# A change to a kernel

A Trainium2 kernel in raw Bass. Each change is traced through the code before it is run; then its result is given, and at the end why.

## The inputs

From the reference program:

~~~python
kernel_name = 'mk_seq_postln_d1_jaxref_r4_0ffbc5'
_drawn_inputs = setup_inputs
def setup_inputs(seed: int=0):
    np.random.seed(seed)
    _w = jnp.asarray
    def _L0_attn_setup():
        import math
        import jax, jax.numpy as jnp
        import numpy as np
        NUM_HEAD = 16
        EMB = 512
        HEAD_DIM = EMB // NUM_HEAD
        B, T = (2, 512)
        def get_slopes(n):
            start = 2 ** (-2 ** (-(math.log2(n) - 3)))
            return np.array([start * start ** i for i in range(n)], dtype=np.float32)
        key = jax.random.key(seed)
        ks = jax.random.split(key, 5)
        x = jax.random.normal(ks[0], (B, T, EMB), jnp.float32)
        def w(k, scale=0.02):
            return jax.random.normal(k, (EMB, EMB), jnp.float32) * scale
        return {'x': x, 'Wq': w(ks[1]), 'bq': jnp.zeros((EMB,), jnp.float32), 'Wk': w(ks[2]), 'bk': jnp.zeros((EMB,), jnp.float32), 'Wv': w(ks[3]), 'bv': jnp.zeros((EMB,), jnp.float32), 'Wo': w(ks[4], scale=0.02 / math.sqrt(24)), 'bo': jnp.zeros((EMB,), jnp.float32)}
    _L0_attn_in = _L0_attn_setup()
    def _L0_ffn_setup():
        import jax, jax.numpy as jnp
        import numpy as np
        D_MODEL = 512
        D_FF = 2048
        N_EXPERTS = 4
        B, S = (2, 512)
        key = jax.random.key(seed)
        ks = jax.random.split(key, 6)
        scale = 0.02
        return {'hidden_states': jax.random.normal(ks[0], (B, S, D_MODEL), dtype=jnp.float32), 'Wr': jax.random.normal(ks[1], (D_MODEL, N_EXPERTS), dtype=jnp.float32) * scale, 'br': jnp.zeros((N_EXPERTS,), dtype=jnp.float32), 'Wg': jax.random.normal(ks[2], (N_EXPERTS, D_MODEL, D_FF), dtype=jnp.float32) * scale, 'Wu': jax.random.normal(ks[3], (N_EXPERTS, D_MODEL, D_FF), dtype=jnp.float32) * scale, 'Wd': jax.random.normal(ks[4], (N_EXPERTS, D_FF, D_MODEL), dtype=jnp.float32) * scale}
    _L0_ffn_in = _L0_ffn_setup()
    _d = {'L0_attn_x': _L0_attn_in['x'], 'L0_attn_Wq': _L0_attn_in['Wq'], 'L0_attn_bq': _L0_attn_in['bq'], 'L0_attn_Wk': _L0_attn_in['Wk'], 'L0_attn_bk': _L0_attn_in['bk'], 'L0_attn_Wv': _L0_attn_in['Wv'], 'L0_attn_bv': _L0_attn_in['bv'], 'L0_attn_Wo': _L0_attn_in['Wo'], 'L0_attn_bo': _L0_attn_in['bo'], 'L0_ffn_Wr': _L0_ffn_in['Wr'], 'L0_ffn_br': _L0_ffn_in['br'], 'L0_ffn_Wg': _L0_ffn_in['Wg'], 'L0_ffn_Wu': _L0_ffn_in['Wu'], 'L0_ffn_Wd': _L0_ffn_in['Wd']}
    _x0 = _d['L0_attn_x']
    _d['L0_attn_x'] = jax.random.normal(jax.random.fold_in(jax.random.key(seed), 1), (4, 512, 512), dtype=_x0.dtype)
    del _x0
    return _d
def setup_inputs(seed=0):
    import zlib
    import numpy as np
    out = dict(_drawn_inputs(seed))
    spreads = {'L0_attn_bq': (0.0, 0.8),
     'L0_attn_bk': (0.0, 0.8),
     'L0_attn_bv': (0.0, 0.8),
     'L0_attn_bo': (0.0, 0.1),
     'L0_ffn_br': (0.0, 0.394)}
    factors = {'L0_attn_Wq': 8.0, 'L0_attn_Wk': 8.0, 'L0_attn_Wv': 4.601, 'L0_attn_Wo': 3.733}
    for name, (base, spread) in spreads.items():
        noise = np.random.default_rng([zlib.crc32(name.encode()), seed]).standard_normal(out[name].shape)
        drawn = base * np.exp(spread * noise) if base else spread * noise
        out[name] = jnp.asarray(drawn.astype(out[name].dtype))
    for name, factor in factors.items():
        out[name] = (out[name] * factor).astype(out[name].dtype)
    return out
~~~

## The kernel

This version passes the check below. Parts that the changes do not touch are left out, as marked.

~~~python
import math
from collections import deque
from contextlib import ExitStack
import numpy as np
import concourse.bass as bass
from concourse import mybir
F32 = mybir.dt.float32
F32R = mybir.dt.float32r
I32 = mybir.dt.int32
U32 = mybir.dt.uint32
ALU = mybir.AluOpType
ACT = mybir.ActivationFunctionType
AX_X = mybir.AxisListType.X
P = 128
NB, SEQ, D = 4, 512, 512
NH = 16
HD = D // NH
GH = P // HD
KT = D // P
QT = SEQ // P
NG = NB * (NH // GH)
GPB = NH // GH
NT = NB * QT
NE, FF = 4, 2048
NS = NT + NE - 1
SW = NS + NS % 2
NC = FF // P
TRASH = 4096
EPS = 1e-5
MASKED = -1e30
NRS = 4
C_FULL, C_SLOT, C_TOKEN = 0, NT, NT + NS
C_QSCALE = C_TOKEN + NT
C_FIRST = C_QSCALE + KT
C_LANE = C_FIRST + SW + 1
N_SMALL = C_LANE + P
WK, WQ, WV, WO = range(4)
FIRST = {WK: P, WQ: P, WV: 2 * P, WO: D}
UNIT_TILES = ((3,), (0, 1), (2,))
UNITS = [(g, h, tiles) for g in range(NG) for h in range(GH) for tiles in UNIT_TILES]
U = len(UNITS)
PER_HEAD = len(UNIT_TILES)
PER_GROUP = GH * PER_HEAD
T0 = NT - QT
LAST = NB - 1
DONE = (GPB - 1) * GH
NUPS, LN_BUFS, NDS, NX = 2, 4, 4, 2
PAIRS = [tuple(s for s in (s0, s0 + 1) if s < NS) for s0 in range(0, NS, 2)]
NPAIR = len(PAIRS)
U_BANKS, T_BANKS, D_BANKS = (0, 1, 7), (2, 3), (4, 5, 6)
EQ, DIFF, EXPD, MAX, POS, TILES, TMP, W, FULL, PAST = range(10)
R_DIFF, R_HOT, R_LANE = 3, 10, 28
R_ROWS = R_LANE + QT + 1
R_SLOT = R_ROWS + 3
R_OUT = R_SLOT + 4
def columns(n, part):
    return slice(FIRST[n], D) if part else slice(0, FIRST[n])
def part_of(n, m):
    return 0 if (m + 1) * P <= FIRST[n] else 1
def spans(tiles):
    at = 0
    for i in tiles:
        yield i, at, (i + 1) * P
        at += (i + 1) * P
def slopes():
    start = 2 ** (-2 ** (-(math.log2(NH) - 3)))
    return [float(np.float32(start * start ** i)) for i in range(NH)]
def cost_of(job):
    kind, t = job[0], job[1]
    return {"xT": [53] * 4, "K": [213] * 12, "Q": [213] * 12, "V": [107] * 24, "bv_wo": [213] * 12,
            "OT": [53] * (3 if t // QT == LAST else 4), "OP": [213] * (9 if t // QT == LAST else 12),
            "x1t": [53] * 4, "logit": [107] * 8, "OT_last": [53] * 4, "OP_rest": [213] * 3}[kind]
class Plan:
    def __init__(self):
        self.number, self.bank, self.before, self.act_number = {}, {}, {}, {}
        self.slices = {(u, half): [] for u in range(U) for half in range(2)}
        self.taken_at = {u: [] for u in range(U + 4)}
        self.moments_at = {}
        self.normal_at = {}
        self.flushed = {}
        self.used = {}
    def add(self, job, banks):
        n = len(self.number)
        self.number[job] = n + 1
        bank = n % banks
        self.bank[job] = bank
        self.before[job] = self.used.get(bank)
        self.used[bank] = job
        if job[0] not in ("bv_wo", "OP", "OP_rest", "logit"):
            self.act_number[job] = len(self.act_number) + 1
def row_jobs(b, n):
    kinds = ((0, "OT"), (1, "OP"), (3, "logit"), (2, "x1t"))
    return [(kind, b * QT + n - lag) for lag, kind in kinds if 0 <= n - lag < QT]
# ... lines 94 to 104 left out
    def needs(job):
        kind, t = job[0], job[1]
        if kind == "xT":
            return [("x", t)]
        if kind in ("K", "Q"):
            return [("read", "xT", t // GPB, k) for k in range(KT)]
        if kind == "V":
            return [("read", "xT", t * 2 // GPB, k) for k in range(KT)]
        if kind == "OT":
            return [("o", t // QT * NH + (DONE if t // QT == LAST else NH) - 1)]
        return {"OP": [("read", "OT", t)], "x1t": [("ln", t)], "logit": [("read", "x1t", t)], "bv_wo": []}[kind]
    def flush(u):
        nonlocal pending
        for job in pending:
            plan.taken_at[u].append(job)
            plan.flushed[job] = u
            ready.add(("read",) + job)
            if job[0] == "OP" and job[1] < T0:
                later.append(("moments", job[1]))
                later.append(("normal", job[1]))
        pending = []
# ... lines 126 to 145 left out
    def owed():
        return sum(c for _, c in left) + sum(sum(cost_of(j)) for j in queue)
# ... lines 148 to 206 left out
def build(nc, x, Wq, bq, Wk, bk, Wv, bv, Wo, bo, Wr, br, Wg, Wu, Wd,
          c_ident, c_dist, c_before, c_small, c_qscale, out):
    SLOPE = slopes()
    plan = make_plan()
    x1_dram = nc.dram_tensor("x1_scratch", (NT * P, D), F32, kind="Internal").ap()
    x_rows = x.rearrange("b (t p) d -> b p t d", p=P)
    out_rows = out.rearrange("b t d -> (b t) d")
    with ExitStack() as ctx:
        ctx.enter_context(nc.allow_non_contiguous_dma(reason="small vectors laid across partitions"))
        def semaphore(name):
            return ctx.enter_context(nc.semaphore(name))
        banks = [ctx.enter_context(nc.psum_tensor(f"bank{i}", [P, 512], F32)) for i in range(8)]
        side_banks = banks[6:8] + banks[0:4]
        class Map:
            def __init__(self, at):
                self.at = (at + 31) // 32 * 32
            def put(self, name, shape, dtype):
                t = nc.alloc_sbuf_tensor_at(name, shape, dtype, offset=self.at)
                self.at += (4 * int(np.prod(shape[1:])) + 31) // 32 * 32
                return t
        keep = Map(nc._sbuf_addr_for_side("left"))
        ident = keep.put("ident", [P, P], F32)
# ... lines 229 to 246 left out
        p1 = Map(keep.at)
# ... lines 248 to 251 left out
        w_lo.append(p1.put("w_lo3", [P, KT, D], F32R))
        dist = p1.put("dist", [P, SEQ], F32)
        late = Map(p1.at)
        lane_hot = late.put("lane_hot", [P, NT, P], F32R)
        inside = late.put("inside", [P, NT, SW + 1], F32)
        placed = late.put("placed", [P, NT, 3, SW], F32R)
        xT_hi = p1.put("xT_hi", [P, KT, SEQ], F32R)
        xT_lo = p1.put("xT_lo", [P, KT, SEQ], F32R)
        qk_hi = p1.put("qk_hi", [P, 2, SEQ], F32R)
        qk_lo = p1.put("qk_lo", [P, 2, SEQ], F32R)
        k_stack = p1.put("k_stack", [3 * HD, GH, SEQ], F32R)
        q_stack = p1.put("q_stack", [3 * HD, GH, SEQ], F32R)
        v = p1.put("v", [P, 2, QT, 2 * GH, 2 * HD], F32R)
        scores = p1.put("scores", [P, 2, SEQ], F32)
        probs = p1.put("probs", [P, 2, SEQ], F32)
        pT_hi = p1.put("pT_hi", [P, 2, SEQ], F32R)
        pT_lo = p1.put("pT_lo", [P, 2, SEQ], F32R)
        pvT = p1.put("pvT", [2 * HD, SEQ], F32)
        bo_row = p1.put("bo_row", [P, D], F32)
        pv_hi = p1.put("pv_hi", [P, 2, QT, HD], F32)
        pv_sum = p1.put("pv_sum", [P, 2, QT, HD], F32)
        bias_col = p1.put("bias_col", [P, 3, GPB], F32)
        wr = p1.put("wr", [P, KT, NE], F32)
        wr_split = p1.put("wr_split", [P, KT, 2, NE], F32R)
        br_row = p1.put("br_row", [P, NE], F32)
        neg_max = p1.put("neg_max", [P, 2, QT], F32)
        row_sum = p1.put("row_sum", [P, NRS, QT], F32)
        row_inv = p1.put("row_inv", [P, 2, QT], F32)
        before_r = p1.put("before_r", [P, P], F32R)
        ones_r = p1.put("ones_r", [P, P], F32R)
# ... lines 282 to 284 left out
        before = early.put("before", [P, P], F32)
        ones = early.put("ones", [P, P], F32)
        o_tok = p1.put("o_tok", [P, 2, QT, D], F32)
        oT_hi = p1.put("oT_hi", [P, 2, KT, P], F32R)
# ... lines 289 to 294 left out
        p2 = Map(keep.at)
        up_w = [[p2.put(f"up_{part}{k}", [P, NE, 2 * P], F32R) for k in range(KT)] for part in ("hi", "lo")]
        down_w = [p2.put(f"down_{part}", [P, NE, D], F32R) for part in ("hi", "lo")]
        assert p2.at <= after_kqv
        y = p2.put("y", [P, NS, D], F32)
# ... lines 300 to 307 left out
        s_x = [semaphore(f"x_loaded{i}") for i in range(2)]
        s_ident = semaphore("identity_loaded")
        s_const, s_const2 = semaphore("constants_loaded"), semaphore("late_constants_loaded")
        s_w = {(n, part): semaphore(f"w_loaded{n}{part}") for n in range(4) for part in range(1 if n == WO else 2)}
        s_x1 = [semaphore(f"x1_written{n}") for n in range(NX)]
        s_set = semaphore("constants_set")
        s_bq, s_wq = semaphore("bq_scaled"), semaphore("wq_scaled")
        s_wr_hi, s_wr = semaphore("wr_hi_done"), semaphore("wr_split")
        s_counting = semaphore("counting_matrices_set")
        s_whi, s_wlo = semaphore("w_hi_done"), semaphore("w_lo_done")
        s_wo_hi, s_wo = semaphore("wo_hi_done"), semaphore("wo_split")
        s_bv_hi, s_bv = semaphore("bv_hi_done"), semaphore("bv_split")
        s_xbo = semaphore("bias_added_to_x")
        s_stack = [semaphore(f"stacks_loaded{h}") for h in range(GH)]
        s_scores, s_biased, s_exp = semaphore("scores_done"), semaphore("biased_done"), semaphore("exp_done")
        s_pT, s_pThi, s_pTlo = semaphore("pT_done"), semaphore("pT_hi_done"), semaphore("pT_lo_done")
        s_pv, s_pvhi, s_pvsum = semaphore("pv_done"), semaphore("pv_hi_copied"), semaphore("pv_summed")
        s_o, s_pvT, s_back = semaphore("o_done"), semaphore("pvT_copied"), semaphore("values_transposed")
        s_inv = semaphore("row_inverse_done")
        s_side, s_side_act, s_side_dve = semaphore("side_done"), semaphore("side_hi_taken"), semaphore("side_taken")
        s_logit0 = semaphore("logit_half_added")
        s_st, s_mv, s_ln = semaphore("stats_done"), semaphore("moments_done"), semaphore("row_normalised")
        s_var, s_rstd = semaphore("variance_guarded"), semaphore("rstd_done")
        s_route = semaphore("routing_step")
        s_expd = semaphore("gate_exp_done")
        s_counts, s_rank, s_listed = semaphore("counts_done"), semaphore("ranks_done"), semaphore("slots_listed")
        s_placed = semaphore("weights_placed")
        s_upraw = [semaphore(f"up_raw_loaded{n}") for n in range(NUPS)]
        s_downraw = [semaphore(f"down_raw_loaded{n}") for n in range(NDS)]
        s_rows = [semaphore(f"rows_gathered{n}") for n in range(NPAIR)]
        s_uphi, s_uplo, s_uplo_dve = semaphore("up_hi"), semaphore("up_lo_by_pool"), semaphore("up_lo_by_dve")
        s_dhi, s_dlo = semaphore("down_hi"), semaphore("down_lo")
        s_xsT, s_xsThi, s_xsTlo = semaphore("xsT"), semaphore("xsT_hi_done"), semaphore("xsT_lo_done")
        s_up, s_silu, s_h = semaphore("up_products"), semaphore("silu_done"), semaphore("h_done")
        s_hT, s_hThi, s_hTlo = semaphore("hT_done"), semaphore("hT_hi_done"), semaphore("hT_lo_done")
        s_down, s_y = semaphore("down_products"), semaphore("y_added")
        s_fst, s_fmv, s_fln = semaphore("final_stats"), semaphore("final_moments"), semaphore("final_rows")
        s_fvar, s_frstd = semaphore("final_variance"), semaphore("final_rstd")
        s_out = [semaphore(f"out_written{n}") for n in range(LN_BUFS)]
        def done(*job):
            return plan.number[job]
        W_ORDER = [(WK, 0), (WQ, 0), (WV, 0), (WK, 1), (WQ, 1), (WV, 1)]
# ... lines 350 to 352 left out
        def stack_count(g):
            return 16 * 6 * (g + 1)
        def x_count(b):
            return 16 * (b // 2 + 1)
        def scores_count(g, h):
            return (g * GH + h + 1) * PER_HEAD
        def x1_count(t):
            return 16 * (t // NX + 1)
        def up_pool_count(c, e):
            return (c * NE + e + 1) * KT - c
        def residual(t):
            b, i = divmod(t, QT)
            return x_tok[:, (b + 1) % 2, i, :]
        def summed(t):
            return residual(t) if t >= T0 else res[:, t % 2, :]
        def x1_row(t):
            return residual(t) if t >= T0 else x1[:, t % NX, :]
        def o_heads(t):
            b = t // QT
            return b * NH + (DONE if b == LAST else NH)
        def rt(n):
            return route[:, n, :, :]
# ... lines 375 to 380 left out
        def sync(sp):
            def load_weight(n, part):
                cols = columns(n, part)
                w = {WK: Wk, WQ: Wq, WV: Wv, WO: Wo}[n]
                sp.dma_start(w_raw[:, n, :, cols],
                             w.rearrange("(k p) n -> p k n", p=P)[:, :, cols]).then_inc(s_w[n, part], 16)
            def load_x(b):
                sp.dma_start(x_tok[:, (b + 1) % 2, :, :], x_rows[b]).then_inc(s_x[b % 2], 16)
            def load_stacks(g, h):
                sp.wait_ge(s_side_dve, max(done("K", g), done("Q", g)))
                if g:
                    sp.wait_ge(s_scores, scores_count(g - 1, h))
                rows = slice(h * HD, (h + 1) * HD)
                for stack, n, parts in ((k_stack, WK, (qk_hi, qk_hi, qk_lo)), (q_stack, WQ, (qk_hi, qk_lo, qk_hi))):
                    for r, part in enumerate(parts):
                        sp.dma_start(stack[r * HD:(r + 1) * HD, h, :].bitcast(F32),
                                     part[rows, n, :].bitcast(F32)).then_inc(s_stack[h], 16)
            def store_x1(t):
                sp.wait_ge(s_ln, t + 1)
                sp.dma_start(x1_dram[t * P:(t + 1) * P, :], x1_row(t)).then_inc(s_x1[t % NX], 16)
            def load_up(c, e):
                n, idx = (c * NE + e) % NUPS, c * NE + e
                if idx >= NUPS:
                    pc, pe_ = divmod(idx - NUPS, NE)
                    sp.wait_ge(s_uphi, (idx - NUPS + 1) * KT)
                    sp.wait_ge(s_uplo, up_pool_count(pc, pe_))
                    if pc:
                        sp.wait_ge(s_uplo_dve, pc)
                cols = slice(c * P, (c + 1) * P)
                for half, W_ in enumerate((Wg, Wu)):
                    sp.dma_start(up_raw[:, n, :, half, :],
                                 W_[e].rearrange("(k p) f -> p k f", p=P)[:, :, cols]).then_inc(s_upraw[n], 16)
            def load_down(c, e):
                idx = c * NE + e
                if idx >= NDS:
                    sp.wait_ge(s_dhi, idx - NDS + 1)
                    sp.wait_ge(s_dlo, idx - NDS + 1)
                sp.dma_start(down_raw[:, idx % NDS, :],
                             Wd[e, c * P:(c + 1) * P, :]).then_inc(s_downraw[idx % NDS], 16)
            sp.dma_start(ident[:, :], c_ident).then_inc(s_ident, 16)
            load_x(0)
            for n in (WK, WQ, WV):
# ... lines 423 to 475 left out
        def tensor(pe):
            def products(bank_ap, st_hi, st_lo, mv_hi, mv_lo, tiles, i0, i1):
                steps = [(a, b, k) for k in tiles for a, b in ((st_hi, mv_hi), (st_lo, mv_hi), (st_hi, mv_lo))]
                for i in range(i0, min(i1, len(steps))):
                    a, b, k = steps[i]
                    mm = pe.matmul(bank_ap, a(k), b(k), start=(i == 0), stop=(i == len(steps) - 1))
                return mm
# ... lines 483 to 566 left out
            def unit_scores(u):
                g, h, tiles = UNITS[u]
                bank = banks[u % 2]
                if u % PER_HEAD == 0:
                    pe.wait_ge(s_stack[h], stack_count(g))
                if u >= 2:
                    pe.wait_ge(s_biased, u - 1)
                for i, at, width in spans(tiles):
                    mm = pe.matmul(bank[:, at:at + width], q_stack[:, h, i * P:(i + 1) * P], k_stack[:, h, 0:width],
                                   start=True, stop=True)
                mm.then_inc(s_scores, 1)
            def unit_transpose(u):
                blocks = sum(i + 1 for i in UNITS[u][2])
                bank = banks[2 + u % 2]
                pe.wait_ge(s_exp, u + 1)
                if u >= 2:
                    pe.wait_ge(s_pTlo, u - 1)
                for j in range(blocks):
                    mm = pe.transpose(bank[:, j * P:(j + 1) * P], probs[:, u % 2, j * P:(j + 1) * P], ident[:, :])
                mm.then_inc(s_pT, 1)
            def unit_values(u):
                g, h, tiles = UNITS[u]
                hd = g * GH + h
                bank = banks[4 + hd % 2]
                pe.wait_ge(s_pTlo, u + 1)
                if u % (2 * PER_GROUP) == 0:
                    pe.wait_ge(s_side_dve, done("V", g // 2, 1))
                if u % PER_HEAD == 0 and hd >= 2:
                    pe.wait_ge(s_pvsum, hd - 1)
                for i, at, _ in spans(tiles):
                    for j in range(i + 1):
                        for part in (pT_hi, pT_lo):
                            mm = pe.matmul(bank[0:2 * HD, i * P:(i + 1) * P], v[:, g // 2 % 2, j, g % 2 * GH + h, :],
                                           part[:, u % 2, at + j * P:at + (j + 1) * P],
                                           start=(j == 0 and part is pT_hi), stop=(j == i and part is pT_lo))
                mm.then_inc(s_pv, 1)
            def head_values(hd):
                bank = banks[4 + hd % 2]
                pe.wait_ge(s_pvT, hd + 1)
                for i in range(QT):
                    mm = pe.transpose(bank[:, i * 2 * HD:(i + 1) * 2 * HD], pvT[:, i * P:(i + 1) * P],
                                      ident[0:2 * HD, 0:2 * HD])
                mm.then_inc(s_back, 1)
            for job in list(plan.number)[0:KT + 4]:
                side(job, 0, len(cost_of(job)))
            for u in range(U + 3):
# ... lines 613 to 619 left out
                if u >= 3:
                    unit_values(u - 3)
                    if u >= 4 + PER_HEAD and (u - 4) % PER_HEAD == 0:
                        head_values((u - 4) // PER_HEAD - 1)
                if u < U:
                    for job, i0, i1 in plan.slices[u, 1]:
# ... lines 626 to 646 left out
            def split_rows(s):
                bank = banks[4 + s % 3]
                pe.wait_ge(s_rows[s // 2], 16 * len(PAIRS[s // 2]))
                if s >= 3:
                    pe.wait_ge(s_xsTlo, s - 2)
                for k in range(KT):
                    mm = pe.transpose(bank[:, k * P:(k + 1) * P], y[:, s, k * P:(k + 1) * P], ident[:, :])
                mm.then_inc(s_xsT, 1)
            def up_pair(c, pr):
                idx = c * NPAIR + pr
# ... lines 657 to 681 left out
            def transpose_pair(c, pr):
                idx = c * NPAIR + pr
                bank = banks[T_BANKS[idx % 2]]
                pe.wait_ge(s_h, idx + 1)
                if idx >= 2:
                    pe.wait_ge(s_hTlo, idx - 1)
                for n in range(len(PAIRS[pr])):
                    mm = pe.transpose(bank[:, n * P:(n + 1) * P], h_tok[:, idx % 2, n, :], ident[:, :])
                mm.then_inc(s_hT, 1)
# ... lines 691 to 713 left out
        def scalar(act):
            def split_weight(n, part):
                cols = columns(n, part)
                if n == WQ:
                    act.wait_ge(s_wq, part + 1)
                else:
                    act.wait_ge(s_w[n, part], 16)
                act.activation(w_hi[n][:, :, cols], w_raw[:, n, :, cols], ACT.Copy).then_inc(s_whi, 1)
            def take(job):
                if job not in plan.act_number:
                    return
                kind, t = job[0], job[1]
                bank = side_banks[plan.bank[job]]
                act.wait_ge(s_side, plan.number[job])
                if kind == "xT":
                    if t:
                        act.wait_ge(s_side, max(done("K", t * GPB - 1), done("Q", t * GPB - 1), done("V", t * GPB // 2 - 1, 1)))
                    hi = act.activation(xT_hi[:, job[2], :], bank[:, :], ACT.Copy)
                elif kind in ("K", "Q"):
                    n, m = {"K": WK, "Q": WQ}[kind], t % GPB
                    if t == 0:
                        act.wait_ge(s_const, 16 * 5)
                        act.wait_ge(s_bq, 1)
                    else:
                        for h in range(GH):
                            act.wait_ge(s_stack[h], stack_count(t - 1))
                    hi = act.activation(qk_hi[:, n, :], bank[:, :], ACT.Identity, bias=bias_col[:, n, m:m + 1])
                elif kind == "V":
                    j = slice(2 * job[2], 2 * job[2] + 2)
                    if t >= 2:
                        act.wait_ge(s_pv, (2 * t - 2) * PER_GROUP)
                    hi = act.activation(v[:, t % 2, j, :, 0:HD],
                                        bank[:, :].rearrange("p (j h d) -> p j h d", j=2, h=2 * GH), ACT.Copy)
                elif kind == "OT":
                    n = (KT if t < T0 else KT - 1) * P
                    if t >= 2:
                        act.wait_ge(s_side, done("OP", t - 2))
                    hi = act.activation(oT_hi[:, t % 2, :, :].rearrange("p k n -> p (k n)")[:, 0:n], bank[:, 0:n], ACT.Copy)
                elif kind == "OT_last":
                    act.wait_ge(s_side, done("OP", NT - 1))
                    hi = act.activation(oT_hi[:, 0, :, :].rearrange("p k n -> p (k n)"), bank[:, :], ACT.Copy)
                else:
                    if t >= 2:
                        act.wait_ge(s_side, done("logit", t - 2))
                    hi = act.activation(x1T_hi[:, t % 2, :, :].rearrange("p k n -> p (k n)"), bank[:, :], ACT.Copy)
                hi.then_inc(s_side_act, 1)
            def unit_exp(u):
                g, h, tiles = UNITS[u]
                hd = g * GH + h
                act.wait_ge(s_biased, u + 1)
                if u >= 2:
                    act.wait_ge(s_pT, u - 1)
                if u % PER_HEAD == 0 and hd >= NRS:
                    act.wait_ge(s_inv, hd - NRS + 1)
                for i, at, width in spans(tiles):
                    ex = act.activation(probs[:, u % 2, at:at + width], scores[:, u % 2, at:at + width], ACT.Exp, scale=-1.0,
                                        bias=neg_max[:, u % 2, i:i + 1], accum_out=row_sum[:, hd % NRS, i:i + 1])
                ex.then_inc(s_exp, 1)
            def unit_transposed(u):
                blocks = sum(i + 1 for i in UNITS[u][2])
                act.wait_ge(s_pT, u + 1)
                if u >= 2:
                    act.wait_ge(s_pv, u - 1)
                act.activation(pT_hi[:, u % 2, 0:blocks * P], banks[2 + u % 2][:, 0:blocks * P], ACT.Copy).then_inc(s_pThi, 1)
            def head_copied(hd):
                act.wait_ge(s_pv, (hd + 1) * PER_HEAD)
                if hd >= 1:
                    act.wait_ge(s_back, hd)
                act.activation(pvT[:, :], banks[4 + hd % 2][0:2 * HD, :], ACT.Copy).then_inc(s_pvT, 1)
            def head_values(hd):
                parts = banks[4 + hd % 2][:, 0:QT * 2 * HD].rearrange("p (i s d) -> p i s d", i=QT, s=2)
                act.wait_ge(s_back, hd + 1)
                if hd >= 2:
                    act.wait_ge(s_pvsum, hd - 1)
                act.activation(pv_hi[:, hd % 2, :, :], parts[:, :, 0, :], ACT.Copy).then_inc(s_pvhi, 1)
            def split_up(c, e):
                idx = c * NE + e
                act.wait_ge(s_upraw[idx % NUPS], 32 * (idx // NUPS + 1))
                if c:
                    act.wait_ge(s_up, c * NPAIR)
                else:
                    act.wait_ge(s_side, kqv_done)
                for k in range(KT):
                    act.activation(up_w[0][k][:, e, :], up_raw[:, idx % NUPS, k, :, :].rearrange("p g f -> p (g f)"),
                                   ACT.Copy).then_inc(s_uphi, 1)
            for k in range(KT):
                take(("xT", 0, k))
# ... lines 801 to 833 left out
            def split_rows(s):
                act.wait_ge(s_xsT, s + 1)
                act.activation(xsT_hi[:, s, :, :].rearrange("p k n -> p (k n)"), banks[4 + s % 3][:, :],
                               ACT.Copy).then_inc(s_xsThi, 1)
            def split_down(c, e):
                idx = c * NE + e
                act.wait_ge(s_downraw[idx % NDS], 16 * (idx // NDS + 1))
                if c:
                    act.wait_ge(s_down, c * NS)
                act.activation(down_w[0][:, e, :], down_raw[:, idx % NDS, :], ACT.Copy).then_inc(s_dhi, 1)
            def gate_pair(c, pr):
                idx, m = c * NPAIR + pr, len(PAIRS[pr])
                gu = banks[U_BANKS[idx % 3]][:, 0:m * 2 * P].rearrange("p (s g f) -> p s g f", s=m, g=2)
                act.wait_ge(s_up, idx + 1)
                if idx >= 2:
                    act.wait_ge(s_h, idx - 1)
                act.activation(silu[:, idx % 2, 0:m, :], gu[:, :, 0, :], ACT.Silu).then_inc(s_silu, 1)
            def transposed_pair(c, pr):
                idx, m = c * NPAIR + pr, len(PAIRS[pr])
                act.wait_ge(s_hT, idx + 1)
                if c:
                    act.wait_ge(s_down, c * NS)
                act.activation(hT_hi[:, 2 * pr:2 * pr + m, :].rearrange("p s f -> p (s f)"),
                               banks[T_BANKS[idx % 2]][:, 0:m * P], ACT.Copy).then_inc(s_hThi, 1)
            for c in range(NC):
                for pr in range(NPAIR):
# ... lines 860 to 872 left out
        def vector(dve):
            def split_weight(n, part):
                cols = columns(n, part)
                dve.wait_ge(s_whi, w_count[n, part])
                dve.tensor_tensor(w_lo[n][:, :, cols], w_raw[:, n, :, cols], w_hi[n][:, :, cols].bitcast(F32),
                                  ALU.subtract).then_inc(s_wlo, 1)
            def take(job):
                kind, t = job[0], job[1]
                bank = side_banks[plan.bank[job]]
                if job in plan.act_number:
                    dve.wait_ge(s_side_act, plan.act_number[job])
                else:
                    dve.wait_ge(s_side, plan.number[job])
                if kind == "xT":
                    lo = dve.tensor_tensor(xT_lo[:, job[2], :], bank[:, :], xT_hi[:, job[2], :].bitcast(F32), ALU.subtract)
                elif kind in ("K", "Q"):
                    n, m = {"K": WK, "Q": WQ}[kind], t % GPB
                    lo = dve.scalar_tensor_tensor(qk_lo[:, n, :], bank[:, :], bias_col[:, n, m:m + 1],
                                                  qk_hi[:, n, :].bitcast(F32), ALU.add, ALU.subtract)
                elif kind == "V":
                    j = slice(2 * job[2], 2 * job[2] + 2)
                    lo = dve.tensor_tensor(v[:, t % 2, j, :, HD:2 * HD],
                                           bank[:, :].rearrange("p (j h d) -> p j h d", j=2, h=2 * GH),
                                           v[:, t % 2, j, :, 0:HD].bitcast(F32), ALU.subtract)
                elif kind == "bv_wo":
                    dve.wait_ge(s_const2, 16 * 5)
                    lo = dve.tensor_tensor(bo_row[:, :], bank[:, :], bo_row[:, :], ALU.add)
                elif kind in ("OT", "OT_last"):
                    n = (KT if kind == "OT_last" or t < T0 else KT - 1) * P
                    buf = 0 if kind == "OT_last" else t % 2
                    lo = dve.tensor_tensor(oT_lo[:, buf, :, :].rearrange("p k n -> p (k n)")[:, 0:n], bank[:, 0:n],
                                           oT_hi[:, buf, :, :].rearrange("p k n -> p (k n)")[:, 0:n].bitcast(F32), ALU.subtract)
                elif kind in ("OP", "OP_rest"):
                    dve.wait_ge(s_xbo, t // QT + 1)
                    if kind == "OP_rest":
                        dve.wait_ge(s_side_dve, done("OP", t))
                    elif 2 <= t < T0:
                        dve.wait_ge(s_ln, t - 1)
                    lo = dve.tensor_tensor(summed(t), bank[:, :], residual(t), ALU.add)
                elif kind == "x1t":
                    lo = dve.tensor_tensor(x1T_lo[:, t % 2, :, :].rearrange("p k n -> p (k n)"), bank[:, :],
                                           x1T_hi[:, t % 2, :, :].rearrange("p k n -> p (k n)").bitcast(F32), ALU.subtract)
                else:
                    dve.tensor_tensor(logits[:, t, :], bank[:, 0:NE], br_row[:, :], ALU.add).then_inc(s_logit0, 1)
                    dve.wait_ge(s_logit0, t + 1)
                    lo = dve.tensor_tensor(logits[:, t, :], bank[:, NE:2 * NE], logits[:, t, :], ALU.add)
                lo.then_inc(s_side_dve, 1)
            def moments(t):
                dve.wait_ge(s_side_dve, done("OP_rest" if t >= T0 else "OP", t))
                dve.bn_stats(stats[:, t % 2, :], summed(t)).then_inc(s_st, 1)
                dve.wait_ge(s_st, t + 1)
                dve.bn_aggr(mv[:, t % 2, :], stats[:, t % 2, :]).then_inc(s_mv, 1)
            def normalise(t):
                dve.wait_ge(s_rstd, t + 1)
                if NX <= t < T0:
                    dve.wait_ge(s_x1[t % NX], x1_count(t - NX))
                    dve.wait_ge(s_side, done("x1t", t - NX))
                dve.tensor_scalar(x1_row(t), summed(t), mv[:, t % 2, 0:1], rstd[:, t % 2, 1:2],
                                  ALU.subtract, ALU.mult).then_inc(s_ln, 1)
            def unit_biased(u):
# ... lines 933 to 936 left out
                if u >= 2:
                    dve.wait_ge(s_exp, u - 1)
                for i, at, width in spans(tiles):
                    bi = dve.tensor_tensor_reduce(
                        out=scores[:, u % 2, at:at + width], in0=banks[u % 2][:, at:at + width], in1=dist[:, SEQ - width:SEQ],
                        scale=-SLOPE[(g % GPB) * GH + h], scalar=3e38, op0=ALU.add, op1=ALU.min,
                        accum_out=neg_max[:, u % 2, i:i + 1])
                bi.then_inc(s_biased, 1)
            def unit_transposed(u):
                blocks = sum(i + 1 for i in UNITS[u][2])
                dve.wait_ge(s_pThi, u + 1)
                dve.tensor_tensor(pT_lo[:, u % 2, 0:blocks * P], banks[2 + u % 2][:, 0:blocks * P],
                                  pT_hi[:, u % 2, 0:blocks * P].bitcast(F32), ALU.subtract).then_inc(s_pTlo, 1)
            def head_values(hd):
                parts = banks[4 + hd % 2][:, 0:QT * 2 * HD].rearrange("p (i s d) -> p i s d", i=QT, s=2)
                dve.wait_ge(s_exp, (hd + 1) * PER_HEAD)
                if hd >= 2:
                    dve.wait_ge(s_o, hd - 1)
                dve.reciprocal(row_inv[:, hd % 2, :], row_sum[:, hd % NRS, :]).then_inc(s_inv, 1)
                dve.wait_ge(s_pvhi, hd + 1)
                dve.tensor_tensor(pv_sum[:, hd % 2, :, :], parts[:, :, 1, :], pv_hi[:, hd % 2, :, :],
                                  ALU.add).then_inc(s_pvsum, 1)
            for k in range(KT):
                take(("xT", 0, k))
# ... lines 961 to 970 left out
            for u in range(U + 3):
# ... lines 972 to 979 left out
                if 2 <= u < U + 2:
                    unit_transposed(u - 2)
                if u >= 4 + PER_HEAD and (u - 4) % PER_HEAD == 0:
                    head_values((u - 4) // PER_HEAD - 1)
            head_values(NB * NH - 1)
            for job in plan.after_loop + plan.tail[0:1]:
# ... lines 986 to 995 left out
            def step(instruction):
                steps[0] += 1
                instruction.then_inc(s_route, 1)
                dve.wait_ge(s_route, steps[0])
# ... lines 1000 to 1057 left out
            def split_rows(s):
                dve.wait_ge(s_xsThi, s + 1)
                dve.tensor_tensor(xsT_lo[:, s, :, :].rearrange("p k n -> p (k n)"), banks[4 + s % 3][:, :],
                                  xsT_hi[:, s, :, :].rearrange("p k n -> p (k n)").bitcast(F32),
                                  ALU.subtract).then_inc(s_xsTlo, 1)
            def split_down(c, e):
                idx = c * NE + e
                dve.wait_ge(s_dhi, idx + 1)
                dve.tensor_tensor(down_w[1][:, e, :], down_raw[:, idx % NDS, :], down_w[0][:, e, :].bitcast(F32),
                                  ALU.subtract).then_inc(s_dlo, 1)
            def gate_pair(c, pr):
                idx, m = c * NPAIR + pr, len(PAIRS[pr])
                gu = banks[U_BANKS[idx % 3]][:, 0:m * 2 * P].rearrange("p (s g f) -> p s g f", s=m, g=2)
                dve.wait_ge(s_silu, idx + 1)
                if idx >= 2:
                    dve.wait_ge(s_hT, idx - 1)
                for n, s in enumerate(PAIRS[pr]):
                    hh = dve.scalar_tensor_tensor(h_tok[:, idx % 2, n, :], gu[:, n, 1, :], row_weight[:, s:s + 1],
                                                  silu[:, idx % 2, n, :], ALU.mult, ALU.mult)
                hh.then_inc(s_h, 1)
            def transposed_pair(c, pr):
                idx, m = c * NPAIR + pr, len(PAIRS[pr])
                dve.wait_ge(s_hThi, idx + 1)
                dve.tensor_tensor(hT_lo[:, 2 * pr:2 * pr + m, :].rearrange("p s f -> p (s f)"),
                                  banks[T_BANKS[idx % 2]][:, 0:m * P],
                                  hT_hi[:, 2 * pr:2 * pr + m, :].rearrange("p s f -> p (s f)").bitcast(F32),
                                  ALU.subtract).then_inc(s_hTlo, 1)
            def add_down(c, s):
                idx = c * NS + s
                dve.wait_ge(s_down, idx + 1)
                if c:
                    dve.wait_ge(s_y, idx - NS + 1)
                dve.tensor_tensor(y[:, s, :], banks[D_BANKS[idx % 3]][:, :], y[:, s, :], ALU.add).then_inc(s_y, 1)
            def final_moments(s):
                dve.wait_ge(s_y, (NC - 1) * NS + s + 1)
                dve.bn_stats(stats[:, s % 2, :], y[:, s, :]).then_inc(s_fst, 1)
                dve.wait_ge(s_fst, s + 1)
                dve.bn_aggr(mv[:, s % 2, :], stats[:, s % 2, :]).then_inc(s_fmv, 1)
            def final_row(s):
                dve.wait_ge(s_frstd, s + 1)
                if s >= LN_BUFS:
                    dve.wait_ge(s_out[s % LN_BUFS], 16 * (s // LN_BUFS))
                else:
                    dve.wait_ge(s_uphi, NC * NE * KT)
                    dve.wait_ge(s_uplo, up_pool_count(NC - 1, NE - 1))
                dve.tensor_scalar(out_rows_sb[s % LN_BUFS][:, :], y[:, s, :], mv[:, s % 2, 0:1], rstd[:, s % 2, 1:2],
                                  ALU.subtract, ALU.mult).then_inc(s_fln, 1)
# ... lines 1105 to 1128 left out
        def gpsimd(pool):
            pool.memset(mhalf[:, :], -0.5)
            pool.memset(ones[:, :], 1.0)
            pool.memset(hot_pad[:, :, :].bitcast(F32), 0.0).then_inc(s_set, 1)
            pool.wait_ge(s_const, 16 * 5)
            pool.tensor_tensor(bias_col[:, 1, :], bias_col[:, 1, :], small[:, C_QSCALE:C_QSCALE + KT],
                               ALU.mult).then_inc(s_bq, 1)
            for part in range(2):
# ... lines 1137 to 1144 left out
            pool.tensor_tensor(wr_split[:, :, 1, :], wr[:, :, :], wr_split[:, :, 0, :].bitcast(F32),
                               ALU.subtract).then_inc(s_wr, 1)
            pool.wait_ge(s_set, 1)
            pool.tensor_copy(before_r[:, :], before[:, :])
            pool.tensor_copy(ones_r[:, :], ones[:, :]).then_inc(s_counting, 1)
            pool.wait_ge(s_w[WO, 0], 16)
            pool.tensor_copy(w_hi[WO][:, :, :], w_raw[:, WO, :, :]).then_inc(s_wo_hi, 1)
# ... lines 1152 to 1160 left out
            def add_bias_to_x(b):
                pool.wait_ge(s_side_dve, max(done("bv_wo", 0), xT_count[b]))
                for j in range(QT):
                    add = pool.tensor_tensor(x_tok[:, (b + 1) % 2, j, :], x_tok[:, (b + 1) % 2, j, :], bo_row[:, :], ALU.add)
                add.then_inc(s_xbo, 1)
            def inverse_deviation(t):
                pool.wait_ge(s_mv, t + 1)
                pool.tensor_scalar(rstd[:, t % 2, 0:1], mv[:, t % 2, 1:2], EPS, None, ALU.add).then_inc(s_var, 1)
                pool.wait_ge(s_var, t + 1)
                pool.tensor_tensor(rstd[:, t % 2, 1:2], rstd[:, t % 2, 0:1], mhalf[:, :], ALU.pow).then_inc(s_rstd, 1)
            def head_values(hd):
                g, h = divmod(hd, GH)
                b, m = divmod(g, GPB)
                if hd == 0:
                    pool.wait_ge(s_wo, 1)
                    pool.wait_ge(s_wlo, len(W_ORDER))
                pool.wait_ge(s_pvsum, hd + 1)
                if b >= 2 and g % GPB == 0 and h == 0:
                    pool.wait_ge(s_side, done("OT", (b - 2) * QT + QT - 1))
                pool.tensor_tensor(o_tok[:, b % 2, :, m * P + h * HD:m * P + (h + 1) * HD], pv_sum[:, hd % 2, :, :],
                                   row_inv[:, hd % 2, :].unsqueeze(2).to_broadcast([P, QT, HD]), ALU.mult).then_inc(s_o, 1)
            def split_up(c, e):
                idx = c * NE + e
                for k in range(KT):
                    if c and e == 0 and k == 0:
                        continue
                    pool.wait_ge(s_uphi, idx * KT + k + 1)
                    pool.tensor_tensor(up_w[1][k][:, e, :], up_raw[:, idx % NUPS, k, :, :].rearrange("p g f -> p (g f)"),
                                       up_w[0][k][:, e, :].bitcast(F32), ALU.subtract).then_inc(s_uplo, 1)
            for u in range(U + 3):
# ... lines 1191 to 1195 left out
                if u < U and g == NG - 1 and step in (1, 3):
                    split_up(0, step // 2)
                if u >= 4 + PER_HEAD and (u - 4) % PER_HEAD == 0:
                    head_values((u - 4) // PER_HEAD - 1)
                if u < U and step == PER_GROUP - 1 and g % GPB == GPB - 1 and g + 1 < NG:
                    add_bias_to_x(g // GPB + 1)
# ... lines 1202 to 1214 left out
            for t in range(NT - NX, NT):
                pool.wait_ge(s_x1[t % NX], x1_count(t))
            for s in range(NS):
                pool.indirect_dma_start(
                    out=y[:, s, :], out_offset=None, in_=x1_dram,
                    in_offset=bass.IndirectOffsetOnAxis(ap=row_token[:, s:s + 1].bitcast(U32), axis=0),
                    bounds_check=NT * P - 1, oob_is_err=False).then_inc(s_rows[s // 2], 16)
            def final_deviation(s):
                pool.wait_ge(s_fmv, s + 1)
                pool.tensor_scalar(rstd[:, s % 2, 0:1], mv[:, s % 2, 1:2], EPS, None, ALU.add).then_inc(s_fvar, 1)
                pool.wait_ge(s_fvar, s + 1)
                pool.tensor_tensor(rstd[:, s % 2, 1:2], rstd[:, s % 2, 0:1], mhalf[:, :], ALU.pow).then_inc(s_frstd, 1)
            def final_store(s):
                pool.wait_ge(s_fln, s + 1)
                pool.indirect_dma_start(
                    out=out_rows, out_offset=bass.IndirectOffsetOnAxis(ap=out_token[:, s:s + 1].bitcast(U32), axis=0),
                    in_=out_rows_sb[s % LN_BUFS][:, :], in_offset=None, bounds_check=NT * P - 1,
                    oob_is_err=False).then_inc(s_out[s % LN_BUFS], 16)
# ... lines 1233 to 1248 left out
_INS = ["x", "Wq", "bq", "Wk", "bk", "Wv", "bv", "Wo", "bo"]
_FFN = ["Wr", "br", "Wg", "Wu", "Wd"]
# ... lines 1251 to 1269 left out
def kernel(**inputs):
# ... lines 1271 to 1275 left out
    for name, a in named + list(constants().items()):
        a = np.ascontiguousarray(a)
        arrays[f"in_{name}_dram"] = a
        args.append(nc.dram_tensor(f"in_{name}_dram", a.shape, mybir.dt.from_np(a.dtype), kind="ExternalInput").ap())
    out = nc.dram_tensor("out_dram", (NB, SEQ, D), F32, kind="ExternalOutput").ap()
# ... lines 1281 to 1284 left out
~~~

## The check

Each version is built for the chip and then run in the instruction-level simulator with its race detector on. The run must end, and the outputs must be finite and agree with the reference within bounds. A version can fail by a data race, a semaphore race, a deadlock, NaN or inf, wrong values, a read of memory that it has not written, or a refusal by the build. The simulator fills memory that was never written with NaN and refuses most reads of bytes that still belong to an earlier tile.

## Change 1, to the kernel above

~~~diff
--- before.py
+++ after.py
@@ -26,9 +26,9 @@
 SW = NS + NS % 2
 NC = FF // P
 TRASH = 4096
+VW = 2 * HD + 1
 EPS = 1e-5
 MASKED = -1e30
-NRS = 4
 C_FULL, C_SLOT, C_TOKEN = 0, NT, NT + NS
 C_QSCALE = C_TOKEN + NT
 C_FIRST = C_QSCALE + KT
@@ -44,6 +44,7 @@
 T0 = NT - QT
 LAST = NB - 1
 DONE = (GPB - 1) * GH
+AHEAD = 6
 NUPS, LN_BUFS, NDS, NX = 2, 4, 4, 2
 PAIRS = [tuple(s for s in (s0, s0 + 1) if s < NS) for s0 in range(0, NS, 2)]
 NPAIR = len(PAIRS)
@@ -261,12 +262,12 @@
         qk_lo = p1.put("qk_lo", [P, 2, SEQ], F32R)
         k_stack = p1.put("k_stack", [3 * HD, GH, SEQ], F32R)
         q_stack = p1.put("q_stack", [3 * HD, GH, SEQ], F32R)
-        v = p1.put("v", [P, 2, QT, 2 * GH, 2 * HD], F32R)
+        v = p1.put("v", [P, 2, QT, 2 * GH, VW], F32R)
         scores = p1.put("scores", [P, 2, SEQ], F32)
         probs = p1.put("probs", [P, 2, SEQ], F32)
         pT_hi = p1.put("pT_hi", [P, 2, SEQ], F32R)
         pT_lo = p1.put("pT_lo", [P, 2, SEQ], F32R)
-        pvT = p1.put("pvT", [2 * HD, SEQ], F32)
+        pvT = p1.put("pvT", [VW, SEQ], F32)
         bo_row = p1.put("bo_row", [P, D], F32)
         pv_hi = p1.put("pv_hi", [P, 2, QT, HD], F32)
         pv_sum = p1.put("pv_sum", [P, 2, QT, HD], F32)
@@ -275,7 +276,6 @@
         wr_split = p1.put("wr_split", [P, KT, 2, NE], F32R)
         br_row = p1.put("br_row", [P, NE], F32)
         neg_max = p1.put("neg_max", [P, 2, QT], F32)
-        row_sum = p1.put("row_sum", [P, NRS, QT], F32)
         row_inv = p1.put("row_inv", [P, 2, QT], F32)
         before_r = p1.put("before_r", [P, P], F32R)
         ones_r = p1.put("ones_r", [P, P], F32R)
@@ -323,7 +323,7 @@
         s_pT, s_pThi, s_pTlo = semaphore("pT_done"), semaphore("pT_hi_done"), semaphore("pT_lo_done")
         s_pv, s_pvhi, s_pvsum = semaphore("pv_done"), semaphore("pv_hi_copied"), semaphore("pv_summed")
         s_o, s_pvT, s_back = semaphore("o_done"), semaphore("pvT_copied"), semaphore("values_transposed")
-        s_inv = semaphore("row_inverse_done")
+        s_inv, s_vones = semaphore("row_inverse_done"), semaphore("ones_column_set")
         s_side, s_side_act, s_side_dve = semaphore("side_done"), semaphore("side_hi_taken"), semaphore("side_taken")
         s_logit0 = semaphore("logit_half_added")
         s_st, s_mv, s_ln = semaphore("stats_done"), semaphore("moments_done"), semaphore("row_normalised")
@@ -591,12 +591,14 @@
                 pe.wait_ge(s_pTlo, u + 1)
                 if u % (2 * PER_GROUP) == 0:
                     pe.wait_ge(s_side_dve, done("V", g // 2, 1))
+                if u == 0:
+                    pe.wait_ge(s_vones, 2 * QT)
                 if u % PER_HEAD == 0 and hd >= 2:
                     pe.wait_ge(s_pvsum, hd - 1)
                 for i, at, _ in spans(tiles):
                     for j in range(i + 1):
                         for part in (pT_hi, pT_lo):
-                            mm = pe.matmul(bank[0:2 * HD, i * P:(i + 1) * P], v[:, g // 2 % 2, j, g % 2 * GH + h, :],
+                            mm = pe.matmul(bank[0:VW, i * P:(i + 1) * P], v[:, g // 2 % 2, j, g % 2 * GH + h, :],
                                            part[:, u % 2, at + j * P:at + (j + 1) * P],
                                            start=(j == 0 and part is pT_hi), stop=(j == i and part is pT_lo))
                 mm.then_inc(s_pv, 1)
@@ -604,8 +606,7 @@
                 bank = banks[4 + hd % 2]
                 pe.wait_ge(s_pvT, hd + 1)
                 for i in range(QT):
-                    mm = pe.transpose(bank[:, i * 2 * HD:(i + 1) * 2 * HD], pvT[:, i * P:(i + 1) * P],
-                                      ident[0:2 * HD, 0:2 * HD])
+                    mm = pe.transpose(bank[:, i * VW:(i + 1) * VW], pvT[:, i * P:(i + 1) * P], ident[0:VW, 0:VW])
                 mm.then_inc(s_back, 1)
             for job in list(plan.number)[0:KT + 4]:
                 side(job, 0, len(cost_of(job)))
@@ -759,15 +760,12 @@
                 hi.then_inc(s_side_act, 1)
             def unit_exp(u):
                 g, h, tiles = UNITS[u]
-                hd = g * GH + h
                 act.wait_ge(s_biased, u + 1)
                 if u >= 2:
                     act.wait_ge(s_pT, u - 1)
-                if u % PER_HEAD == 0 and hd >= NRS:
-                    act.wait_ge(s_inv, hd - NRS + 1)
                 for i, at, width in spans(tiles):
                     ex = act.activation(probs[:, u % 2, at:at + width], scores[:, u % 2, at:at + width], ACT.Exp, scale=-1.0,
-                                        bias=neg_max[:, u % 2, i:i + 1], accum_out=row_sum[:, hd % NRS, i:i + 1])
+                                        bias=neg_max[:, u % 2, i:i + 1])
                 ex.then_inc(s_exp, 1)
             def unit_transposed(u):
                 blocks = sum(i + 1 for i in UNITS[u][2])
@@ -779,13 +777,13 @@
                 act.wait_ge(s_pv, (hd + 1) * PER_HEAD)
                 if hd >= 1:
                     act.wait_ge(s_back, hd)
-                act.activation(pvT[:, :], banks[4 + hd % 2][0:2 * HD, :], ACT.Copy).then_inc(s_pvT, 1)
+                act.activation(pvT[:, :], banks[4 + hd % 2][0:VW, :], ACT.Copy).then_inc(s_pvT, 1)
             def head_values(hd):
-                parts = banks[4 + hd % 2][:, 0:QT * 2 * HD].rearrange("p (i s d) -> p i s d", i=QT, s=2)
+                parts = banks[4 + hd % 2][:, 0:QT * VW].rearrange("p (i d) -> p i d", i=QT)
                 act.wait_ge(s_back, hd + 1)
                 if hd >= 2:
                     act.wait_ge(s_pvsum, hd - 1)
-                act.activation(pv_hi[:, hd % 2, :, :], parts[:, :, 0, :], ACT.Copy).then_inc(s_pvhi, 1)
+                act.activation(pv_hi[:, hd % 2, :, :], parts[:, :, 0:HD], ACT.Copy).then_inc(s_pvhi, 1)
             def split_up(c, e):
                 idx = c * NE + e
                 act.wait_ge(s_upraw[idx % NUPS], 32 * (idx // NUPS + 1))
@@ -948,13 +946,13 @@
                 dve.tensor_tensor(pT_lo[:, u % 2, 0:blocks * P], banks[2 + u % 2][:, 0:blocks * P],
                                   pT_hi[:, u % 2, 0:blocks * P].bitcast(F32), ALU.subtract).then_inc(s_pTlo, 1)
             def head_values(hd):
-                parts = banks[4 + hd % 2][:, 0:QT * 2 * HD].rearrange("p (i s d) -> p i s d", i=QT, s=2)
-                dve.wait_ge(s_exp, (hd + 1) * PER_HEAD)
+                parts = banks[4 + hd % 2][:, 0:QT * VW].rearrange("p (i d) -> p i d", i=QT)
+                dve.wait_ge(s_back, hd + 1)
                 if hd >= 2:
                     dve.wait_ge(s_o, hd - 1)
-                dve.reciprocal(row_inv[:, hd % 2, :], row_sum[:, hd % NRS, :]).then_inc(s_inv, 1)
+                dve.reciprocal(row_inv[:, hd % 2, :], parts[:, :, 2 * HD]).then_inc(s_inv, 1)
                 dve.wait_ge(s_pvhi, hd + 1)
-                dve.tensor_tensor(pv_sum[:, hd % 2, :, :], parts[:, :, 1, :], pv_hi[:, hd % 2, :, :],
+                dve.tensor_tensor(pv_sum[:, hd % 2, :, :], parts[:, :, HD:2 * HD], pv_hi[:, hd % 2, :, :],
                                   ALU.add).then_inc(s_pvsum, 1)
             for k in range(KT):
                 take(("xT", 0, k))
@@ -1130,6 +1128,10 @@
             pool.memset(mhalf[:, :], -0.5)
             pool.memset(ones[:, :], 1.0)
             pool.memset(hot_pad[:, :, :].bitcast(F32), 0.0).then_inc(s_set, 1)
+            pool.wait_ge(s_set, 1)
+            for n in range(2):
+                for j in range(QT):
+                    pool.tensor_copy(v[:, n, j, :, 2 * HD], ones[:, 0:2 * GH]).then_inc(s_vones, 1)
             pool.wait_ge(s_const, 16 * 5)
             pool.tensor_tensor(bias_col[:, 1, :], bias_col[:, 1, :], small[:, C_QSCALE:C_QSCALE + KT],
                                ALU.mult).then_inc(s_bq, 1)
@@ -1174,6 +1176,7 @@
                 if hd == 0:
                     pool.wait_ge(s_wo, 1)
                     pool.wait_ge(s_wlo, len(W_ORDER))
+                pool.wait_ge(s_inv, hd + 1)
                 pool.wait_ge(s_pvsum, hd + 1)
                 if b >= 2 and g % GPB == 0 and h == 0:
                     pool.wait_ge(s_side, done("OT", (b - 2) * QT + QT - 1))
@@ -1215,6 +1218,8 @@
             for t in range(NT - NX, NT):
                 pool.wait_ge(s_x1[t % NX], x1_count(t))
             for s in range(NS):
+                if s >= AHEAD:
+                    pool.wait_ge(s_xsT, s - AHEAD + 1)
                 pool.indirect_dma_start(
                     out=y[:, s, :], out_offset=None, in_=x1_dram,
                     in_offset=bass.IndirectOffsetOnAxis(ap=row_token[:, s:s + 1].bitcast(U32), axis=0),
~~~

### Trace

1. The diff, hunk by hunk.
- Constants: `VW = 2 * HD + 1` = 65 is added, `NRS` goes, `AHEAD = 6` is added.
- SBUF: `v` becomes [P, 2, QT, 8, 65], `pvT` becomes [65, 512], `row_sum` goes.
- Semaphores: `s_vones` is added.
- TensorE: `unit_values` waits for `s_vones` >= 8 and writes `bank[0:65]`; the transposes write 65 columns each.
- ScalarE: `unit_exp` loses `accum_out` and its `s_inv` wait. `head_copied` copies 65 rows. `head_values` reads `parts[:, :, 0:HD]`.
- VectorE: the reciprocal reads PSUM column `2 * HD` after `s_back`; the `s_exp` wait goes.
- GpSimd: eight copies of ones into `v`, a wait on `s_inv`, and a wait on `s_xsT` before gathers with s >= 6.

2. Space. `v` was 2*4*8*64*4 = 16384 bytes per partition and is now 16640, so it adds 256. `row_sum` gave back 4*4*4 = 64. `pvT` keeps 2048 bytes per partition. Net growth is 192 bytes, and the full total cannot be formed. `p2.at <= after_kqv` concerns the region of the weights, which lies before `v`. The `late` tiles hold 8192 + 1344 + 3840 = 13376 bytes and start at `xT_hi`; `xT_hi` and `xT_lo` hold 16384, so they do not reach the new column.

3. Who writes column 64 of `v`? `pool.tensor_copy(v[:, n, j, :, 2 * HD], ones[:, 0:2 * GH])` has a [P, 8] output and a [P, 8] input, both in SBUF. The loops cover n = 0, 1 and j = 0..3, giving 8 increments. `pe.wait_ge(s_vones, 2 * QT)` asks for exactly 8. ScalarE writes columns 0..31 and VectorE 32..63, so no V job overwrites column 64 in any later batch. It is written as F32R, by a copy that converts 1.0 exactly.

4. Is `ones` ready? The memset of `ones` precedes the one that increments `s_set`, and `pool.wait_ge(s_set, 1)` follows. The Trainium skill (GPSIMD engine reference) warns that a Pool instruction reading another core's partitions needs a wait. Here each core reads its own partitions, and the wait stands as well. The old copy to `ones_r` still comes later, so `ones` is not reused before it.

5. The matmul. The stationary operand is `v[..., :]`, 65 contiguous elements starting at multiples of 260 bytes, which are 4-byte aligned. Output starts at partition 0 with 65 rows, and the moving count stays at 128. Could an odd count be refused for F32R? `SW = NS + NS % 2` pads 19 to 20, where `placed` is an F32R operand, which suggests an evenness rule somewhere. Its matmul is not printed. The odd count here is in the stationary operand, while the moving count and output row length are 128. The Trainium skill does not say, so a residual risk remains.

6. Accumulation bits. The output touches three quadrants instead of two. Each tile i opens with `start` at j = 0 in `pT_hi` and closes before the next tile begins. Clearing the bank's bits leaves finished data alone. Tiles 3, then 0 and 1, then 2 fill all 512 columns of rows 0..64.

7. Transpose back. `pvT[:, i*128:(i+1)*128]` is [65, 128], the identity is [65, 65] and the output is [128, 65]. Four blocks take 260 columns of 512, in one bank. `pvT` is F32, so the transpose is the plain fp32 kind. `parts` is `(i d)` with i = 4, d = 65: hi 0:32, lo 32:64, sum 64. All three names agree.

8. Value of the sum. Column 64 is the sum of `pT_hi + pT_lo` over the same key blocks for which `accum_out` summed `probs`. The hi and lo parts restore the probability to near fp32. The reciprocal therefore gets the same denominator.

9. Order on `row_inv`. For hd = 0, VectorE waits for `s_back` >= 1, reciprocates and increments `s_inv`; GpSimd waits for `s_inv` >= 1 and `s_pvsum` >= 1. For hd = 2 the buffer is reused after `s_o` >= 1. For hd = 63 it waits for `s_o` >= 62, which covers hd 61. The removed `s_inv` wait protected only `row_sum`, and the `s_exp` wait is implied by the chain through `s_pT`, `s_pv`, `s_pvT` and `s_back`.

10. The bank of the head. Can TensorE overwrite it under the reciprocal? `unit_values` for hd + 2 waits for `s_pvsum` >= hd + 1, and that instruction follows the reciprocal on VectorE. It also follows `s_pvhi`, so the ScalarE read is covered.

11. Two readers. ScalarE's `pv_hi` copy and the new reciprocal both start after `s_back` with nothing between them, on one bank and all quadrants. Formerly VectorE touched the bank only after `s_pvhi`. The Trainium skill's PSUM page counts read against read as a collision on silicon. As a memory race there is no writer, and both return the same bytes in any order. Whether the detector reports two reads is not settled by the printed lines. This stays open as a possible B.

12. The gather throttle. Gather 6 waits for `s_xsT` >= 1, which needs pair 0, gathers 0 and 1. Gather 7 waits for 2. Gather 12 waits for 7, whose row 6 needs gathers 6 and 7. Gather 18 waits for 13, whose row 12 needs gathers 12 and 13. No pair waits on itself. On TensorE row 3 waits for `s_xsTlo` >= 1, made by ScalarE and then VectorE.

13. Could TensorE need later GpSimd work between rows? `up_pair(0, pr)` needs the lo halves of every expert. The loop issues `split_up(0, 0)` and `split_up(0, 1)`; where experts 2 and 3 are split, and how TensorE mixes rows with products, is left out. If those splits followed the gathers and an `up_pair` preceded row 12, a hang would follow. The printed lines do not show it.

14. Weighing. Counts, shapes, values and buffer reuse close. The riskiest new access is the reciprocal's PSUM read: `dve.wait_ge(s_back, hd + 1)` orders it after the writer, and `s_pvsum` orders the next writer after it. Open risks, in order, are the unordered two-engine read of that bank, the gather wait against unseen GpSimd order, and the odd F32R stationary width. None is certain, so a pass is the likeliest result.

Verdict before the run: it passes the check (chance of passing: 64 in 100).

### Result

The version failed with a data race.

~~~text
PsumBankConflict: PSUM bank conflict (core 0): Activation READ(bank4) and the earlier DVE READ(bank4) both use PSUM bank 4, partitions 0-31, and nothing orders them: the earlier instruction is DVE instruction #46 and engine Activation is only synchronized with DVE instructions through #44.
Prior Instruction I-26257 : DVE Reciprocal wait:S[values_transposed]>=1 out=[dt.float32@row_inv_100_set:[[8, 128], [1, 4]]] in=[dt.float32@bank4_set+64:[[512, 128], [65, 4]]]  update:S[row_inverse_done]++1
Current Instruction I-2319 : ACT Activation wait:S[values_transposed]>=1 out=[dt.float32@pv_hi_93_set:[[256, 128], [1, 128]]] in=[dt.float32@bank4_set:[[512, 128], [65, 4], [1, 32]], 0, 1, 0] func=ActivationFunctionType.Copy  update:S[pv_hi_copied]++1
~~~

## Trying a fix

Step 11 found this fault: the Activation READ(bank4) is I-2319, the `pv_hi` copy, and the DVE READ(bank4) is I-26257, the reciprocal at `bank4_set+64`. Both wait only for `values_transposed` >= 1. The reciprocal must wait for `s_pvhi`, as the sum after it already does.

~~~diff
--- before.py
+++ after.py
@@ -948,9 +948,8 @@
             def head_values(hd):
                 parts = banks[4 + hd % 2][:, 0:QT * VW].rearrange("p (i d) -> p i d", i=QT)
-                dve.wait_ge(s_back, hd + 1)
+                dve.wait_ge(s_pvhi, hd + 1)
                 if hd >= 2:
                     dve.wait_ge(s_o, hd - 1)
                 dve.reciprocal(row_inv[:, hd % 2, :], parts[:, :, 2 * HD]).then_inc(s_inv, 1)
-                dve.wait_ge(s_pvhi, hd + 1)
                 dve.tensor_tensor(pv_sum[:, hd % 2, :, :], parts[:, :, HD:2 * HD], pv_hi[:, hd % 2, :, :],
                                   ALU.add).then_inc(s_pvsum, 1)
~~~

ScalarE increments `s_pvhi` on the copy that itself waited for `s_back`, so the reciprocal now follows both the transposes and the ScalarE read. The copy waits for no later VectorE work of its head, so no cycle arises, and `s_pvsum` still guards the bank's next writer. Counts and space are unchanged. The remaining risk is a fault that this early stop hid, most likely the gather wait on `s_xsT` against GpSimd order left out; a pass is likelier. Chance of passing: 80 in 100.

The patched version passed the check.

The run confirms that the reciprocal behind `s_pvhi` clears the conflict, and that the gather wait, named as the remaining risk over left-out lines, brought no failure in the simulator; the patched version was not run on a chip. The patch cures the fault and keeps the whole change. It gives up only the freedom of the reciprocal to overlap ScalarE's copy. The fault asks only for an order between the two reads, and the patch picks one of the two possible orders.

## Why change 1 failed

The PSUM page of the Trainium skill decides the case: two engines must not access one bank × quadrant at once, reads against reads included. That columns 64 and 0..31 of each 65-column block are disjoint does not help.

In the kernel before the change, the reciprocal read `row_sum` in SBUF, and VectorE's only read of the bank there stood behind `dve.wait_ge(s_pvhi, hd + 1)`.

On a chip. When the reads overlap, the page reports `PSUM_COLLISION`, status 1004, and mostly wrong data in the readers. This kernel was not run on one.

The trace in hindsight. Step 11 reached the exact pair, then misjudged it: "both return the same bytes in any order". The PSUM page says colliding readers mostly get wrong data, so the page it cited contradicts that sentence. Step 11 also left open whether the detector reports two reads; the result shows that it does, as a PSUM bank conflict counted as a data race. The page's rule and the pair that step 11 had found were enough to know a fault on the chip, and so to lean towards a failure.

Step 14 repeats the error: it calls the open pair a mere risk and names `s_back` and `s_pvsum` as closing the reciprocal's read. These order it against TensorE before and after, but not against ScalarE.

The other two risks it ranks, the gather gate with `AHEAD` and the 65-wide F32R operand, both remain in the patched version and met no complaint in the simulator. The counts in steps 2, 3, 7 and 12 recount correctly.

To carry over. When a change adds a PSUM access, such as by moving an operand from SBUF to PSUM, or takes away a wait around one, list every engine that touches that bank between its writer and its next writer, and require an order, by a wait or a chain of waits, between any two accesses by different engines to one bank × quadrant, even for two reads of disjoint columns.
